# A change to a kernel

A Trainium2 kernel in raw Bass. Each change is traced through the code before it is run; then its result is given, and at the end why.

## The inputs

From the reference program:

~~~python
kernel_name = 'mk_conv_preact_d2_conv_nhwc768_r2_1bedc6'
~~~

The reference program's inputs, by name, type and shape:

~~~text
x: float32 [2, 48, 48, 384]
L0_conv_registers: float32 [16, 384]
L0_conv_qkv_w: float32 [1152, 384]
L0_conv_qkv_b: float32 [1152]
L0_conv_out_w: float32 [384, 384]
L0_conv_out_b: float32 [384]
L1_conv_router_w: float32 [4, 384]
L1_conv_router_b: float32 [4]
L1_conv_fc1_w: float32 [4, 96, 384]
L1_conv_fc1_b: float32 [4, 96]
L1_conv_fc2_w: float32 [4, 384, 96]
L1_conv_fc2_b: float32 [4, 384]
~~~

## The kernel

This version passes the check below. Parts that the changes do not touch are left out, as marked.

~~~python
# ... lines 1 to 7 stand in the diff
N = H * W
P = 128
KC = C // P
HEADS, DH = 4, 32
REGS = 16
WIN = 7
TR, TC = 8, 16
STRIPS, TPS = H // TR, W // TC
TILES = STRIPS * TPS
SN = TPS * P
RR, RC = TR + WIN - 1, TC + WIN - 1
RK = RR * RC
KEYS = RK + REGS
ROWS = (5, 5, 4)
LEN = (5 * RC, 5 * RC, 4 * RC + REGS)
AT = (0, 5 * RC, 10 * RC)
GROUPS, EPS = 32, 1e-5
WS = 16.0
SCORE = DH ** -0.5 / WS ** 2
EXPERTS, HID = 4, 96
LAST0 = H - TR - 3
PADROWS = LAST0 + RR - H
KPAD = PADROWS * W
STAGES = IMAGES * KC
GCH = 768
GN_STEPS = KC * (N // GCH)
def build(nc, x, wqkv, wo, fc1, fc2, rw, regs, qkb, bv, ob, fb1, fb2, rb, masks, gmat, ident, ident16, tri, out):
    ctx = ExitStack()
    with ctx:
        sb = lambda name, shape, dt=F32: ctx.enter_context(nc.sbuf_tensor(name, shape, dt))
        sem = lambda name: ctx.enter_context(nc.semaphore(name))
# ... lines 39 to 52 stand in the diff
        ID = sb("ID", [P, P])
        QT = sb("QT", [P, 2, 2, SN], F16)
        KT = sb("KT", [P, 2, 2, SN], F16)
        VT = sb("VT", [P, 2, TPS, P])
# ... lines 57 to 70 stand in the diff
        gs = cols["gs"].rearrange("p (c s) -> p c s", s=2)
        wraw = QS[:, 0:2 * 3 * KC * C].bitcast(F32)
        oraw = KS[:, 0:2 * KC * C].bitcast(F32)
        rraw = KS[:, 2 * KC * C:2 * KC * C + 2 * KC * REGS].bitcast(F32)
        vreg_sb = KS[:, 4096:4096 + 2 * C].bitcast(F32)
# ... lines 76 to 78 left out
        st6 = O32[:, :, :].rearrange("p t n -> p (t n)")[:, 0:KC * STRIPS * 6].rearrange("p (c s e) -> p c s e", c=KC, e=6)
# ... lines 80 to 83 left out
        f1raw = QS[:, 0:2 * KC * C].bitcast(F32)
        f2raw = QS[:, 2 * KC * C:4 * KC * C].bitcast(F32)
        rwraw = QS[:, 4 * KC * C:4 * KC * C + 2 * KC * EXPERTS].bitcast(F32)
        b2raw = QS[:, 4 * KC * C + 64:4 * KC * C + 64 + 2 * C].bitcast(F32)
        G2 = QS[:, 6 * KC * C:8 * KC * C].bitcast(F32).rearrange("p (k n) -> p k n", k=KC)
# ... lines 89 to 93 left out
        CX = k32[:, 4 * SN:4 * SN + 2 * C].rearrange("p (t n) -> p t n", t=2)
        r32 = k32[:, 6 * SN:]
# ... lines 96 to 107 left out
        CH = c16[:, 0:72].rearrange("p (t e) -> p t e", e=EXPERTS)
        CL = c16[:, 72:144].rearrange("p (t e) -> p t e", e=EXPERTS)
        CS = c16[:, 144:336].rearrange("p (t n) -> p t n", t=2)
        CT = c16[:, 336:336 + 2 * SN].rearrange("p (t n) -> p t n", t=2)
# ... lines 112 to 117 stand in the diff
        xh = lambda img, s, c, n0, n: XH[:, bass.ds(img * (2 * KC * N) + (s * KC + c) * N + n0, n)]
        S_BANK = lambda h: ps[:, h, :]
        T_BANK = lambda i: ps[:, 4 + i, :]
# ... lines 121 to 138 stand in the diff
            eng.wait_ge(sem, count)
        block = ctx.enter_context(nc.Block())
        def strip_walk(eng, st, body):
            t0, p0 = eng.snap(st * TILES), eng.snap(st * (TILES // 2))
            body(0, 0, t0, p0)
            with eng.Fori(0, 2) as m:
                t1, p1 = eng.snap(st * TILES + m * 6), eng.snap(st * (TILES // 2) + m * 3)
                body(1, m, t1, p1)
                body(2, m, t1, p1)
            t2, p2 = eng.snap(st * TILES), eng.snap(st * (TILES // 2))
            body(5, 0, t2, p2)
        def x_strip(img, a):
            base = X[:, :].rearrange("p (i k n) -> p i k n", i=IMAGES, k=KC)
            return base[:, bass.ds(img, 1), :, bass.ds(a * SN, SN)].rearrange("p i k n -> p (i k) n")
        def expert_walk(eng, img, hidden, result):
            def both(i, m, prior):
                n0 = eng.snap(img * STRIPS + m * 2)
# ... lines 156 to 159 left out
            with eng.Fori(0, 2) as m:
# ... lines 161 to 163 left out
            if result:
                result(5, eng.snap(img * STRIPS + 5), 5)
        ct_bank = ps[0:96, 5, 0:SN // 2].bitcast(F16)
        def flat(t, part):
            return t[:, part, :, :].rearrange("p k n -> p (k n)")
        def region_view(ap):
            return bass.AP(ap.tensor, ap.offset, [list(ap.ap[0]), [W, RR], [1, RC]])
        raster = lambda ap: ap.rearrange("p (b r c) -> p r b c", r=TR, b=TPS)
        @block.sync
        def _(sp):
            for img in range(IMAGES):
# ... lines 175 to 181 stand in the diff
                             zeros).then_inc(s["vpad"], 16)
            sp.wait_ge(s["vpad"], 32)
            sp.wait_ge(s["vr_sb"], 1)
# ... lines 185 to 240 stand in the diff
            for j in range(3):
                sp.dma_start(b2raw[DH * j:DH * j + EXPERTS, :], fb2).then_inc(s["b2_in"], 16)
            sp.dma_start(TRI.rearrange("p i j -> p (i j)"), tri).then_inc(s["tri_in"], 16)
            sp.dma_start(ID16, ident16).then_inc(s["id16_in"], 16)
            sp.dma_start(G2, gmat).then_inc(s["c2_in"], 16)
            with sp.Fori(0, IMAGES) as img:
                with sp.Fori(0, STRIPS) as a:
                    n = sp.snap(img * STRIPS + a)
                    sp.wait_ge(s["y_done"], n * KC + KC + CREDIT)
                    sp.dma_start(out[bass.ds(img, 1), :, :, bass.ds(a * SN, SN)].rearrange("i p k n -> (i p) k n"),
                                 x_strip(img, a)).then_inc(s["y_out"], 16)
# ... lines 252 to 258 stand in the diff
                                   (rb.partition_broadcast(P), cols["rb"], "b_in")):
                pool.dma_start(dst, src).then_inc(s[name], 16)
            def low_halves(img, n):
                for i in range(GN_STEPS):
                    c, n0 = divmod(i * GCH, N)
# ... lines 264 to 269 left out
            with pool.Fori(0, STAGES) as st:
                def split(i, m, tile0, pair0):
                    for b in range(TPS):
                        t = 3 * i + b
                        n0 = pool.snap(m * (2 * SN) + t * P)
                        counted(pool, s["norm"], done(tile0 + t))
                        hi, lo = OS[:, bass.ds(n0, P)], OS[:, bass.ds(n0 + N, P)]
                        nc.gpsimd.tensor_copy(hi, O32[:, t % 2, :]).then_inc(s["ohi"], 1)
                        pool.wait_ge(s["ohi"], tile0 + t + 1)
                        nc.gpsimd.tensor_tensor(lo, O32[:, t % 2, :], hi, ALU.subtract).then_inc(s["osplit"], 1)
                strip_walk(pool, st, split)
            pool.wait_ge(s["op_done"], STAGES * STRIPS + CREDIT)
            nc.gpsimd.memset(CS, 0.0).then_inc(s["csz"], 1)
            pool.wait_ge(s["csz"], 1)
            with pool.Fori(0, IMAGES) as img:
                low_halves(img, pool.snap(img + IMAGES))
                counted(pool, s["comb"], img + 1)
                with pool.Fori(0, STRIPS // 2) as m:
                    for i in range(2 * TPS):
                        tile = pool.snap(img * TILES + m * (2 * TPS) + i)
                        e0 = pool.snap(m * (2 * TPS * EXPERTS) + i * EXPERTS)
                        pool.wait_ge(s["cb_mm"], gone(tile))
                        one = lambda ap: ap.rearrange("p t e -> p (t e)")[:, bass.ds(e0, EXPERTS)]
                        nc.gpsimd.tensor_copy(CX[:, i % 2, :].rearrange("p (e h) -> p e h", e=EXPERTS),
                                              one(CB).unsqueeze(2).broadcast_to([P, EXPERTS, HID]))
                        for j, part in enumerate((CH, CL, CH)):
                            last = nc.gpsimd.tensor_copy(CS[:, i % 2, DH * j:DH * j + EXPERTS], one(part))
                        last.then_inc(s["cx_cs"], 1)
                        if i % TPS == TPS - 1:
                            for k in range(KC):
                                unit = pool.snap(img * (STRIPS * KC) + m * (2 * KC) + (i // TPS * KC + k))
                                pool.wait_ge(s["hf"], done(unit))
                                pool.wait_ge(s["hh"], unit + 1)
                                nc.gpsimd.tensor_tensor(HW[:, i // TPS, 1, k, :], HF[:, (i // TPS * 3 + k) % 2, :],
                                                        HW[:, i // TPS, 0, k, :], ALU.subtract).then_inc(s["hl"], 1)
        @block.vector
        def _(dve):
# ... lines 307 to 313 stand in the diff
                    k[0] += 1
                    ins.then_inc(s["chain"], 1)
                    counted(dve, s["chain"], base + k[0])
                return link, k
# ... lines 318 to 322 left out
            V.tensor_scalar(cols["qkb16"], cols["qkb"], WS, None, ALU.mult).then_inc(s["b16"], 1)
# ... lines 324 to 340 left out
            def group_norm(img, n, link):
# ... lines 342 to 349 left out
                V.tensor_tensor(mv[:, :, 1], mv[:, :, 1], cols["sq"], ALU.add).then_inc(s["gn_st"], 1)
                dve.wait_ge(s["gn_mm"], n + 1)
                link(V.tensor_copy(cols["gs"], ps[:, 7, 0:2 * KC]))
                link(V.tensor_tensor(cols["sq"], gs[:, :, 0], gs[:, :, 0], ALU.mult))
                V.scalar_tensor_tensor(out=cols["var"], in0=gs[:, :, 1], scalar=EPS, in1=cols["sq"],
                                       op0=ALU.add, op1=ALU.subtract).then_inc(s["gn_var"], 1)
                dve.wait_ge(s["gn_sd"], n + 1)
                link(V.reciprocal(cols["rstd"], cols["sd"]))
                V.scalar_tensor_tensor(out=cols["nb"], in0=gs[:, :, 0], scalar=-1.0, in1=cols["rstd"],
                                       op0=ALU.mult, op1=ALU.mult).then_inc(s["gn_par"], 1)
                dve.wait_ge(s["gn_par"], n + 1)
                for i in range(GN_STEPS):
                    c, n0 = divmod(i * GCH, N)
                    if not (isinstance(n, int) and n * GN_STEPS + i < 2):
                        dve.wait_ge(s["gn_lo"], n * GN_STEPS + max(i - 1, 0))
                    V.tensor_scalar(gtmp[:, i % 2, :], xs(img, c, n0, GCH), cols["rstd"][:, c:c + 1],
                                    cols["nb"][:, c:c + 1], ALU.mult, ALU.add).then_inc(s["gn_t"], 1)
            GN_LINKS = 6
            for img in range(IMAGES):
                link, k = chain(img * (GN_LINKS + 1))
                dve.wait_ge(s[f"x_in{img}"], 16 * KC)
                group_norm(img, img, link)
                dve.wait_ge(s["gn_hi"], GN_STEPS * (img + 1))
                dve.wait_ge(s["gn_t"], GN_STEPS * (img + 1))
                for c in range(KC):
# ... lines 375 to 391 stand in the diff
                dve.wait_ge(s["rbs"], tile0 + t + 1)
                dve.wait_ge(s["osplit"], gone(tile0 + t))
                V.tensor_tensor(O32[:, p, :], O_BANK(p)[:, 0:P], RB[:, p, :], ALU.mult).then_inc(s["norm"], 1)
            with dve.Fori(0, IMAGES) as img:
                with dve.Fori(0, KC) as g:
                    st = dve.snap(img * KC + g)
                    with dve.Fori(0, STRIPS // 2) as m:
                        for i in (0, 1):
# ... lines 400 to 431 stand in the diff
                                normalise(t - 1, tile0)
                    strip_walk(dve, st, step)
                    normalise(TILES - 1, dve.snap(st * TILES))
                    with dve.Fori(0, STRIPS // 2) as m:
                        for i in (0, 1):
                            n = dve.snap(st * STRIPS + m * 2 + i)
                            dve.wait_ge(s["op_mm"], n + 1)
                            for j in range(KC):
                                xj = xs(img, j, m * (2 * SN) + i * SN, SN)
                                last = V.scalar_tensor_tensor(out=xj, in0=ps[:, 3 * i + j, 0:SN], scalar=1 / WS, in1=xj,
                                                              op0=ALU.mult, op1=ALU.add)
                            last.then_inc(s["op_done"], 1)
            dve.wait_ge(s["op_done"], STAGES * STRIPS + CREDIT)
# ... lines 445 to 454 left out
            with dve.Fori(0, IMAGES) as img:
                link, k = chain(dve.snap(img * LINKS + BASE))
                group_norm(img, dve.snap(img + IMAGES), link)
                dve.wait_ge(s["lg_mm"], img * TILES + TILES)
# ... lines 459 to 464 left out
                pair = [P, TILES, EXPERTS, EXPERTS]
# ... lines 466 to 482 left out
                def weigh(i, n, a):
                    dve.wait_ge(s["cb_mm"], n * TPS + TPS + CREDIT)
                    for k_ in range(KC):
                        u, unit = (3 * i + k_) % 2, n * KC + k_
                        dve.wait_ge(s["ge"], done(unit))
                        dve.wait_ge(s["hl"], gone(unit))
                        V.tensor_tensor(HF[:, u, :], ps[:, 2 + k_, 0:SN], GE[:, u, :], ALU.mult).then_inc(s["hf"], 1)
                def result(i, n, a):
                    for j in range(KC):
                        xj = xs(img, j, a * SN, SN)
                        dve.wait_ge(s["y_mm"], n * KC + j + 1 + Y_CREDIT)
                        V.scalar_tensor_tensor(out=xj, in0=ps[:, 6 + (3 * i + j) % 2, 0:SN], scalar=1 / WS, in1=xj,
                                               op0=ALU.mult, op1=ALU.add).then_inc(s["y_done"], 1)
                expert_walk(dve, img, weigh, result)
        @block.scalar
        def _(act):
# ... lines 499 to 505 left out
            for g in range(KC):
                last = A(KR[:, 0, g, :], ps[:, 0, REGS * g:REGS * (g + 1)], ACT.Identity,
                         bias=cols["qkb16"][:, KC + g:KC + g + 1])
            last.then_inc(s["kr_hi"], 1)
            def group_norm(img, n):
                act.wait_ge(s["gn_var"], n + 1)
                A(cols["sd"], cols["var"], ACT.Sqrt).then_inc(s["gn_sd"], 1)
                act.wait_ge(s["gn_par"], n + 1)
                for i in range(GN_STEPS):
                    c, n0 = divmod(i * GCH, N)
                    A(xh(img, 0, c, n0, GCH), xs(img, c, n0, GCH), ACT.Identity, bias=cols["nb"][:, c:c + 1],
                      scale=cols["rstd"][:, c:c + 1]).then_inc(s["gn_hi"], 1)
# ... lines 518 to 530 stand in the diff
                act.wait_ge(s["pv"], done(tile0 + t))
                nc.scalar.copy(RB[:, t % 2, :], O_BANK(t % 2)[:, P:2 * P]).then_inc(s["rbs"], 1)
            with act.Fori(0, IMAGES) as img:
                with act.Fori(0, KC) as g:
                    st = act.snap(img * KC + g)
                    with act.Fori(0, STRIPS // 2) as m:
                        for i in (0, 1):
# ... lines 538 to 548 stand in the diff
                        for b in range(TPS):
                            t = 3 * i + b
                            exps(t, tile0, (0, 1))
                            keys_out(t, tile0, 0)
# ... lines 553 to 556 left out
                    strip_walk(act, st, step)
                    rb_out(TILES - 1, act.snap(st * TILES))
# ... lines 559 to 564 left out
            for j in range(3):
                last = A(B2[DH * j:DH * j + EXPERTS, :], b2raw[DH * j:DH * j + EXPERTS, :], ACT.Copy, scale=WS)
            last.then_inc(s["b2s"], 1)
            with act.Fori(0, IMAGES) as img:
                group_norm(img, act.snap(img + IMAGES))
                act.wait_ge(s["ex_in"], img + 1)
                A(EX, EX, ACT.Exp).then_inc(s["ex_out"], 1)
                def hidden(i, n, a):
                    for k_ in range(KC):
                        u, unit = (3 * i + k_) % 2, n * KC + k_
                        act.wait_ge(s["h_mm"], unit + 1)
# ... lines 576 to 582 stand in the diff
                        u, unit = (3 * i + k_) % 2, n * KC + k_
                        act.wait_ge(s["hf"], done(unit))
                        nc.scalar.copy(HW[:, i % 2, 0, k_, :], HF[:, u, :]).then_inc(s["hh"], 1)
                expert_walk(act, img, hidden, None)
        @block.tensor
        def _(pe):
            mm = nc.tensor.matmul
            def split_product(bank, lhsT, rhs, steps=KC, finish=True):
                for k in range(steps):
                    for n, (a, b) in enumerate(((0, 0), (0, 1), (1, 0))):
                        last = mm(bank, lhsT(a, k), rhs(b, k), start=(k == 0 and n == 0),
# ... lines 594 to 597 left out
            for g in range(KC):
                last = split_product(ps[:, 0, REGS * g:REGS * (g + 1)], lambda a, k: WQ[:, a, k, C + g * P:C + (g + 1) * P],
                                     lambda b, k: RG[:, b, k, :])
            last.then_inc(s["kr_mm"], 1)
            split_product(ps[0:REGS, 1, 0:C], lambda a, k: RG[:, a, k, :], lambda b, k: WQ[:, b, k, 2 * C:3 * C]
                          ).then_inc(s["vr_mm"], 1)
            def group_means(n, G):
                pe.wait_ge(s["gn_st"], n + 1)
                for j in range(KC):
                    for k in range(KC):
                        last = mm(ps[:, 7, 2 * j:2 * j + 2], G[:, k, j * P:(j + 1) * P], mv[:, k, :], start=(k == 0), stop=(k == KC - 1))
                last.then_inc(s["gn_mm"], 1)
            pe.wait_ge(s["c_in"], 16)
            for img in range(IMAGES):
                group_means(img, G)
            pe.wait_ge(s["kr_lo"], 1)
# ... lines 614 to 642 stand in the diff
                    for h in range(HEADS):
                        mm(O_BANK(p)[DH * h:DH * (h + 1), 0:P], VR[0:LEN[c], p, c, DH * h:DH * (h + 1)],
                           PT[0:LEN[c], p, h, c * P:(c + 1) * P], start=(c == 0), stop=(c == 2))
                nc.tensor.transpose(O_BANK(p)[:, P:2 * P], RX[:, p, :], ID[:, :]).then_inc(s["pv"], 1)
            with pe.Fori(0, IMAGES) as img:
                with pe.Fori(0, KC) as g:
                    st = pe.snap(img * KC + g)
                    counted(pe, s["gn_lo"], img * GN_STEPS + GN_STEPS)
                    counted(pe, s["op_done"], st * STRIPS + CREDIT)
                    with pe.Fori(0, STRIPS // 2) as m:
                        for i in (0, 1):
                            n = pe.snap(st * STRIPS + m * 2 + i)
                            x_ = lambda b, k: xh(img, b, k, m * (2 * SN) + i * SN, SN)
                            pe.wait_ge(s["q_lo"], gone(n))
                            split_product(ps[:, 3 * i, 0:SN], lambda a, k: WQ[:, a, k, bass.ds(g * P, P)], x_).then_inc(s["q_mm"], 1)
                            pe.wait_ge(s["k_lo"], gone(n))
                            split_product(ps[:, 3 * i + 1, 0:SN], lambda a, k: WQ[:, a, k, bass.ds(g * P + C, P)],
                                          lambda b, k: raster(x_(b, k))).then_inc(s["k_mm"], 1)
                            pe.wait_ge(s["v_sb"], gone(n))
                            for b_ in range(TPS):
                                last = split_product(ps[:, 3 * i + 2, P * b_:P * (b_ + 1)],
                                                     lambda a, k: xh(img, a, k, m * (2 * SN) + (i * SN + b_ * P), P),
                                                     lambda b, k: WQ[:, b, k, bass.ds(g * P + 2 * C, P)])
                            last.then_inc(s["v_mm"], 1)
# ... lines 667 to 681 stand in the diff
                            nxt = None
                            if t < TILES - 1:
                                a1 = i + (b + 1) // TPS
                                if a1 == 0 or a1 == 5:
                                    row0 = 0 if a1 == 0 else LAST0
# ... lines 687 to 696 stand in the diff
                    values(TILES - 1, pe.snap(st * TILES), pe.snap(st * (TILES // 2)))
                    counted(pe, s["osplit"], st * TILES + TILES + CREDIT)
                    with pe.Fori(0, STRIPS // 2) as m:
                        for i in (0, 1):
                            n = pe.snap(st * STRIPS + m * 2 + i)
                            pe.wait_ge(s["op_done"], gone(n))
                            for j in range(KC):
                                last = split_product(ps[:, 3 * i + j, 0:SN],
                                                     lambda a, k: WO[:, a, :, :].rearrange("p k n -> p (k n)")[:, bass.ds(g * C + j * P, P)],
                                                     lambda b, k: OS[:, bass.ds(m * (2 * SN) + (i * SN + b * N), SN)], steps=1)
                            last.then_inc(s["op_mm"], 1)
            pe.wait_ge(s["c2_in"], 16)
            pe.wait_ge(s["op_done"], STAGES * STRIPS + CREDIT)
            pe.wait_ge(s["flo"], 4)
            pe.wait_ge(s["id16_in"], 16)
            with pe.Fori(0, IMAGES) as img:
                pe.wait_ge(s["y_done"], img * (STRIPS * KC) + CREDIT)
                group_means(pe.snap(img + IMAGES), G2)
                counted(pe, s["gn_lo"], img * GN_STEPS + (IMAGES + 1) * GN_STEPS)
                with pe.Fori(0, TILES) as t:
                    last = split_product(ps[:, 7, bass.ds(t * EXPERTS, EXPERTS)], lambda a, k: xh(img, a, k, t * P, P),
                                         lambda b, k: RWs[:, b, k, :])
                    last.then_inc(s["lg_mm"], 1)
                def hidden(i, n, a):
                    for b in range(TPS):
                        t = 3 * i + b
# ... lines 723 to 729 stand in the diff
                    a_ = a
                    for k_ in range(KC):
                        u = (3 * i + k_) % 2
                        pe.wait_ge(s["ge"], gone(n * KC + k_))
                        split_product(ps[:, u, 0:SN], lambda a, k: W1[:, a, k, k_ * P:(k_ + 1) * P],
                                      lambda b, k: xh(img, b, k, a_ * SN, SN)).then_inc(s["h_mm"], 1)
# ... lines 736 to 742 stand in the diff
                        split_product(bank, lambda a, k: W2[:, a, k, j * P:(j + 1) * P],
                                      lambda b, k: HW[:, i % 2, b, k, :], finish=False)
# ... lines 745 to 751 stand in the diff
        w = np.clip(q - WIN // 2, 0, size - WIN)[:, None]
        k = start + np.arange(region)[None, :]
        return (k >= w) & (k < w + WIN)
    rows = [near(H, TR, RR, 0, 0), near(H, TR, RR, TR, TR - 3), near(H, TR, RR, H - TR, LAST0)]
    cols = [near(W, TC, RC, TC * b, 13 * b) for b in range(TPS)]
    out = np.zeros((9, P, KEYS), np.float32)
    for a in range(3):
# ... lines 759 to 768 stand in the diff
    def rows(w):
        w = np.asarray(w)
        return np.ascontiguousarray(w.reshape(-1, P, w.shape[-1]).transpose(1, 0, 2))
# ... lines 772 to 774 left out
    def column(b):
        return np.ascontiguousarray(np.asarray(b).reshape(-1, P).T)
    x = np.asarray(x)
    xc = x.reshape(IMAGES, STRIPS, TR, TPS, TC, KC, P).transpose(0, 6, 5, 1, 3, 2, 4).reshape(IMAGES, P, KC, N)
    qkv_b = np.asarray(L0_conv_qkv_b)
    group = np.arange(C) // (C // GROUPS)
    gmat = (group[:, None] == group[None, :]).astype(np.float32) / np.float32(C // GROUPS)
    tri = np.broadcast_to(np.tril(np.ones((EXPERTS, EXPERTS), np.float32), -1).reshape(1, -1), (P, EXPERTS ** 2))
    arrays = {
        "x": np.ascontiguousarray(xc),
        "wqkv": flat(np.asarray(L0_conv_qkv_w).T), "wo": flat(np.asarray(L0_conv_out_w).T),
# ... lines 786 to 802 left out
~~~

## The check

Each version is built for the chip and then run in the instruction-level simulator with its race detector on. The run must end, and the outputs must be finite and agree with the reference within bounds. A version can fail by a data race, a semaphore race, a deadlock, NaN or inf, wrong values, a read of memory that it has not written, or a refusal by the build. The simulator fills memory that was never written with NaN and refuses most reads of bytes that still belong to an earlier tile.

## Change 1, to the kernel above

~~~diff
--- before.py
+++ after.py
@@ -1,7 +1,7 @@
 import concourse.bass as bass
 import concourse.mybir as mybir
 from contextlib import ExitStack
-F32, F16, BF16 = mybir.dt.float32, mybir.dt.float16, mybir.dt.bfloat16
+F32, F16, BF16, U16 = mybir.dt.float32, mybir.dt.float16, mybir.dt.bfloat16, mybir.dt.uint16
 ALU, ACT = mybir.AluOpType, mybir.ActivationFunctionType
 AX = mybir.AxisListType.X
 IMAGES, H, W, C = 2, 48, 48, 384
@@ -39,14 +39,15 @@
         X = sb("X", [P, IMAGES * KC * N])
         XH = sb("XH", [P, IMAGES * 2 * KC * N], F16)
         QS = sb("QS", [P, HEADS * N], F16)
-        KS = sb("KS", [P, HEADS * (N + REGS) + KPAD], F16)
+        KS = sb("KS", [P, HEADS * N + KPAD], F16)
+        KRS = sb("KRS", [P, HEADS, KC, REGS], F16)
         WQ = sb("WQ", [P, 2, KC, 3 * C], F16)
         WO = sb("WO", [P, 2, KC, C], F16)
         OS = sb("OS", [P, 2 * N], F16)
         PT = sb("PT", [P, 2, HEADS, C])
         PR = sb("PR", [P, 2, KEYS])
         VR = sb("VR", [P, 2, 3, P])
-        MK = sb("MK", [P, 2, KEYS], BF16)
+        MK = sb("MK", [P, 2, TPS, KEYS], U16)
         O32 = sb("O32", [P, 2, P])
         RB = sb("RB", [P, 2, P])
         RX = sb("RX", [P, 2, P])
@@ -57,14 +58,14 @@
         BV = sb("BV", [P, C])
         KR = sb("KR", [P, 2, KC, REGS], F16)
         RG = sb("RG", [P, 2, KC, REGS], F16)
-        SM = sb("SM", [P, 160])
+        SM = sb("SM", [P, 116])
         ps = ctx.enter_context(nc.psum_tensor("ps", [P, 8, 512], F32))
         cols, at = {}, 0
         for name, n in (("qkb", 6), ("qkb16", 6), ("ob", 3), ("fb1", 3), ("rb", 4), ("mv", 6), ("sq", 3),
-                        ("gs", 6), ("var", 3), ("sd", 3), ("rstd", 3), ("nb", 3), ("negm", 8), ("rs", 8), ("credit", 16)):
+                        ("gs", 6), ("var", 3), ("sd", 3), ("rstd", 3), ("nb", 3), ("negm", 8), ("rs", 8), ("credit", 48)):
             cols[name] = SM[:, at:at + n]
             at += n
-        assert at <= 160
+        assert at <= 116
         negm = cols["negm"].rearrange("p (t h) -> p t h", t=2)
         rs = cols["rs"].rearrange("p (t h) -> p t h", t=2)
         mv = cols["mv"].rearrange("p (c s) -> p c s", s=2)
@@ -112,6 +113,8 @@
         ID16 = c16[:, 336 + 2 * SN:336 + 2 * SN + P]
         vscr = nc.dram_tensor("vscr", [N + PADROWS * W, P], F32, kind="Internal").ap()
         vrscr = nc.dram_tensor("vrscr", [REGS, C], F32, kind="Internal").ap()
+        qkscr = nc.dram_tensor("qkscr", [2, 2, P, N], F16, kind="Internal").ap()
+        krscr = nc.dram_tensor("krscr", [2, P, KC * REGS], F16, kind="Internal").ap()
         v_rows = vscr.rearrange("(r c) d -> r c d", c=W)
         v_tiles = vscr[0:N, :].rearrange("(a r b c) d -> a b r c d", r=TR, b=TPS, c=TC)
         xs = lambda img, c, n0, n: X[:, bass.ds(img * (KC * N) + c * N + n0, n)]
@@ -121,18 +124,19 @@
         O_BANK = lambda i: ps[:, 6 + i, :]
         names = """w_in wo_in r_in c_in b_in id_in whi wlo wohi wolo rhi rlo b16 kr_mm kr_hi kr_lo vr_mm vr_sb vr_out
             x_in0 x_in1 chain gn_st gn_mm gn_var gn_sd gn_par gn_hi gn_t gn_lo
-            q_mm k_mm v_mm q_hi k_hi q_lo k_lo v_sb kreg_in vreg_in pv norm ohi osplit rinv rbs op_mm op_done
+            q_mm k_mm v_mm q_hi k_hi q_lo k_lo v_sb q_in k_in kr_out krs_in vreg_in m_inner m_first m_next m_last pv norm ohi osplit rinv rbs op_mm op_done
             f_in fhi flo b2_in b2z b2s tri_in id16_in lg_mm ex_in ex_out comb csz cx_cs cb_mm ct_sb kpad vpad c2_in
             h_mm ge hf hh hl y_mm y_done y_out""".split()
         s = {n: sem(n) for n in names}
-        q_in, k_in, v_out, m_in, v_in = ([sem(f"{n}{i}") for i in (0, 1)] for n in ("q_in", "k_in", "v_out", "m_in", "v_in"))
+        q_out, k_out, v_out, v_in = ([sem(f"{n}{i}") for i in (0, 1)] for n in ("q_out", "k_out", "v_out", "v_in"))
         s_mm, ttr, exd, trd, evd = ([sem(f"{n}{h}") for h in range(HEADS)] for n in ("s_mm", "ttr", "exd", "trd", "evd"))
         CREDIT = 2
         credited = [s[n] for n in ("q_lo", "k_lo", "v_sb", "pv", "norm", "osplit", "op_done", "cb_mm", "ge", "hf", "hl",
-                                   "y_done")] + [ttr[3]]
+                                   "y_done", "q_in", "k_in", "ct_sb")] + [ttr[3]] + q_out + k_out + v_out + v_in + s_mm + exd + trd + evd
         gone = lambda n: n + 1
         done = lambda n: n + 1 + CREDIT
-        Y_CREDIT = KC
+        start = lambda n: n + CREDIT
+        Y_CREDIT = 2 * KC
         def counted(eng, sem, count, least=1):
             count = eng.to_reg(count)
             eng.wait_ge(sem, least)
@@ -175,7 +179,7 @@
                 for c in range(KC):
                     sp.dma_start(xs(img, c, 0, N), x[img, :, c, :]).then_inc(s[f"x_in{img}"], 16)
             sp.wait_ge(s["kpad"], 1)
-            zeros = KS[:, HEADS * (N + REGS):].bitcast(F32)
+            zeros = KS[:, HEADS * N:].bitcast(F32)
             half = KPAD // 2
             for i in (0, 1):
                 sp.dma_start(vscr[N + half * i:N + half * (i + 1), :].rearrange("r d -> (r d)").rearrange("(p n) -> p n", p=P),
@@ -185,56 +189,73 @@
             sp.dma_start(vrscr, vreg_sb[0:REGS, :]).then_inc(s["vr_out"], 16)
             sp.wait_ge(s["vr_out"], 16)
             sp.wait_ge(s["kr_lo"], 1)
+            sp.dma_start(krscr.rearrange("s p n -> p s n"), KR[:, :, :, :].rearrange("p s k r -> p s (k r)")).then_inc(s["kr_out"], 16)
+            sp.wait_ge(s["kr_out"], 16)
+            for j, part in enumerate((0, 1, 0)):
+                sp.dma_start(KRS[DH * j:DH * (j + 1), :, :, :].rearrange("d h k r -> d h (k r)"),
+                             krscr[part].rearrange("(h d) n -> d h n", d=DH)).then_inc(s["krs_in"], 16)
+            sp.dma_start(MK[:, 0, :, :], masks[TPS:2 * TPS].rearrange("b p n -> p b n")).then_inc(s["m_inner"], 16)
             with sp.Fori(0, IMAGES) as img:
                 with sp.Fori(0, KC) as g:
                     st = sp.snap(img * KC + g)
+                    sp.wait_ge(ttr[3], st * TILES + CREDIT)
+                    sp.dma_start(MK[:, 1, :, :], masks[0:TPS].rearrange("b p n -> p b n")).then_inc(s["m_first"], 16)
                     sp.wait_ge(s["pv"], st * TILES + CREDIT)
                     for i in (0, 1):
                         sp.dma_start(VR[4 * RC:4 * RC + REGS, i, 2, :], vrscr[:, bass.ds(g * P, P)]).then_inc(s["vreg_in"], 16)
-                        sp.wait_ge(v_in[i], st * (TILES // 2 * 48))
+                        counted(sp, v_in[i], st * (TILES // 2 * 48) + CREDIT)
                     for h in range(HEADS):
-                        sp.wait_ge(s_mm[h], st * TILES)
-                    for j, part in enumerate((0, 1, 0)):
-                        for h in range(HEADS):
-                            sp.dma_start(KS[DH * j:DH * (j + 1), h * (N + REGS) + N:(h + 1) * (N + REGS)],
-                                         KR[DH * h:DH * (h + 1), part, :, :].rearrange("p k r -> p (k r)")[:, bass.ds(g * REGS, REGS)]
-                                         ).then_inc(s["kreg_in"], 16)
-                    with sp.Fori(0, STRIPS // 2) as m:
+                        sp.wait_ge(s_mm[h], st * TILES + CREDIT)
+                    def pair(m):
+                        use = sp.snap(st * (STRIPS // 2) + m)
+                        sp.wait_ge(s["q_in"], use * 48 + CREDIT)
+                        sp.wait_ge(s["k_in"], use * 48 + CREDIT)
                         for i in (0, 1):
-                            a = sp.snap(m * 2 + i)
                             n = sp.snap(st * STRIPS + m * 2 + i)
-                            counted(sp, s["q_hi"], n + 1)
-                            sp.wait_ge(s["q_lo"], done(n))
-                            for j, part in enumerate((0, 0, 1)):
-                                for h in range(HEADS):
-                                    sp.dma_start(QS[DH * j:DH * (j + 1), bass.ds(a * SN + h * N, SN)],
-                                                 QT[DH * h:DH * (h + 1), i, part, :]).then_inc(q_in[i], 16)
-                            counted(sp, s["k_hi"], n + 1)
-                            sp.wait_ge(s["k_lo"], done(n))
-                            for j, part in enumerate((0, 1, 0)):
-                                for h in range(HEADS):
-                                    sp.dma_start(KS[DH * j:DH * (j + 1), bass.ds(a * SN + h * (N + REGS), SN)],
-                                                 KT[DH * h:DH * (h + 1), i, part, :]).then_inc(k_in[i], 16)
-                            sp.wait_ge(s["v_sb"], done(n))
+                            for q, (stage, name, full, moved) in enumerate(((QT, "q", q_out, s["q_lo"]), (KT, "k", k_out, s["k_lo"]))):
+                                counted(sp, s[name + "_hi"], n + 1)
+                                counted(sp, moved, done(n))
+                                sp.dma_start(qkscr[q].rearrange("s p n -> p s n")[:, :, bass.ds(m * (2 * SN) + i * SN, SN)],
+                                             stage[:, i, :, :]).then_inc(full[i], 16)
+                            counted(sp, s["v_sb"], done(n))
                             for b in range(TPS):
-                                sp.dma_start(v_tiles[bass.ds(a, 1), b].rearrange("a r c d -> (a r) c d"),
+                                sp.dma_start(v_tiles[bass.ds(m * 2 + i, 1), b].rearrange("a r c d -> (a r) c d"),
                                              VT[:, i, b, :]).then_inc(v_out[i], 16)
-                    for i in (0, 1):
-                        counted(sp, v_out[i], st * (STRIPS // 2 * 48) + STRIPS // 2 * 48, STRIPS // 2 * 48)
-                    def region(i, m, tile0, pair0):
+                        for q, (stack, full, name, parts) in enumerate(((QS, q_out, "q_in", (0, 0, 1)), (KS, k_out, "k_in", (0, 1, 0)))):
+                            for i in (0, 1):
+                                counted(sp, full[i], use * 16 + 16 + CREDIT, 16)
+                            for j, part in enumerate(parts):
+                                sp.dma_start(stack[DH * j:DH * (j + 1), 0:HEADS * N].rearrange("d (h n) -> d h n", h=HEADS)[
+                                                 :, :, bass.ds(m * (2 * SN), 2 * SN)],
+                                             qkscr[q, part].rearrange("(h d) n -> d h n", d=DH)[:, :, bass.ds(m * (2 * SN), 2 * SN)]
+                                             ).then_inc(s[name], 16)
+                        for i in (0, 1):
+                            counted(sp, v_out[i], use * 48 + 48 + CREDIT, 48)
+                    def region(t, row0, tile0):
+                        sp.wait_ge(s["pv"], gone(tile0 + t))
+                        x0 = 13 * (t % TPS)
+                        for c in range(3):
+                            sp.dma_start(VR[0:ROWS[c] * RC, t % 2, c, :],
+                                         v_rows[bass.ds(row0 + 5 * c, ROWS[c]), x0:x0 + RC, :]).then_inc(v_in[t % 2], 16)
+                    def regions(i, m, tile0, pair0):
                         row0 = 0 if i == 0 else LAST0 if i == 5 else sp.snap(m * (2 * TR) + (i * TR - 3))
-                        kind = 0 if i == 0 else 2 if i == 5 else 1
                         for b in range(TPS):
-                            t = 3 * i + b
-                            sp.wait_ge(ttr[3], gone(tile0 + t))
-                            sp.dma_start(MK[:, t % 2, :], masks[TPS * kind + b]).then_inc(m_in[t % 2], 16)
-                            sp.wait_ge(s["pv"], gone(tile0 + t))
-                            for c in range(3):
-                                sp.dma_start(VR[0:ROWS[c] * RC, t % 2, c, :],
-                                             v_rows[bass.ds(row0 + 5 * c, ROWS[c]), 13 * b:13 * b + RC, :]
-                                             ).then_inc(v_in[t % 2], 16)
-                    strip_walk(sp, st, region)
-            sp.wait_ge(s_mm[3], STAGES * TILES)
+                            t = TPS * i + b
+                            if t >= 2:
+                                region(t, row0, tile0)
+                        if i == 1:
+                            sp.wait_ge(ttr[3], done(tile0 + TPS))
+                            sp.dma_start(MK[:, 1, 0, :], masks[bass.ds(m * TPS + TPS, 1)].rearrange("a p n -> (a p) n")).then_inc(s["m_next"], 16)
+                        if i == 0:
+                            sp.wait_ge(ttr[3], done(tile0 + (TPS - 1)))
+                            sp.dma_start(MK[:, 1, 1:TPS, :], masks[2 * TPS + 1:3 * TPS].rearrange("b p n -> p b n")).then_inc(s["m_last"], 16)
+                    with sp.Fori(0, STRIPS // 2 - 1) as m:
+                        pair(m)
+                    for t in (0, 1):
+                        region(t, 0, sp.snap(st * TILES))
+                    pair(STRIPS // 2 - 1)
+                    strip_walk(sp, st, regions)
+            sp.wait_ge(s_mm[3], STAGES * TILES + CREDIT)
             sp.wait_ge(s["op_done"], STAGES * STRIPS + CREDIT)
             for src, dst in ((fc1, f1raw), (fc2, f2raw), (rw, rwraw)):
                 sp.dma_start(dst, src).then_inc(s["f_in"], 16)
@@ -252,7 +273,7 @@
             sp.wait_ge(s["y_out"], 16 * IMAGES * STRIPS)
         @block.gpsimd
         def _(pool):
-            nc.gpsimd.memset(KS[:, HEADS * (N + REGS):], 0.0).then_inc(s["kpad"], 1)
+            nc.gpsimd.memset(KS[:, HEADS * N:], 0.0).then_inc(s["kpad"], 1)
             for src, dst, name in ((wqkv, wraw, "w_in"), (regs, rraw, "r_in"), (gmat, G, "c_in"), (wo, oraw, "wo_in"),
                                    (ident, ID[:, :], "id_in"), (bv.partition_broadcast(P), BV[:, :], "b_in"),
                                    (qkb, cols["qkb"], "b_in"), (ob, cols["ob"], "b_in"), (fb1, cols["fb1"], "b_in"),
@@ -307,7 +328,7 @@
             V = nc.vector
             for i, x_ in enumerate(credited):
                 V.memset(cols["credit"][:, i:i + 1], 0.0).then_inc(x_, CREDIT)
-            V.memset(cols["credit"][:, 15:16], 0.0).then_inc(s["y_mm"], Y_CREDIT)
+            V.memset(cols["credit"][:, 47:48], 0.0).then_inc(s["y_mm"], Y_CREDIT)
             def chain(base):
                 k = [0]
                 def link(ins):
@@ -375,17 +396,15 @@
                     last = V.tensor_scalar(xs(img, c, 0, N), xs(img, c, 0, N), cols["ob"][:, c:c + 1], None, ALU.add)
                 link(last)
                 assert k[0] == GN_LINKS + 1
-            def maxima(t, tile0, pair0, heads):
+            def maxima(t, tile0, mask, heads):
                 p = t % 2
                 for h in heads:
-                    counted(dve, s_mm[h], tile0 + t + 1)
-                    if h == 0:
-                        counted(dve, m_in[p], (pair0 + t // 2 + 1) * 16, 16)
-                    V.tensor_tensor_reduce(out=S_BANK(h)[:, 0:KEYS], in0=S_BANK(h)[:, 0:KEYS], in1=MK[:, p, :],
+                    counted(dve, s_mm[h], done(tile0 + t))
+                    V.tensor_tensor_reduce(out=S_BANK(h)[:, 0:KEYS], in0=S_BANK(h)[:, 0:KEYS], in1=mask.bitcast(BF16),
                                            scale=-SCORE, scalar=3e38, op0=ALU.add, op1=ALU.min,
                                            accum_out=negm[:, p, h:h + 1]).then_inc(ttr[h], 1)
             def keys_out(t, tile0, h):
-                dve.wait_ge(trd[h], tile0 + t + 1)
+                dve.wait_ge(trd[h], done(tile0 + t))
                 V.tensor_copy(PT[:, t % 2, h, :], T_BANK(h % 2)[:, 0:C]).then_inc(evd[h], 1)
             def normalise(t, tile0):
                 p = t % 2
@@ -400,32 +419,40 @@
                             n = dve.snap(st * STRIPS + m * 2 + i)
                             use = dve.snap(st * (STRIPS // 2) + m)
                             dve.wait_ge(s["q_hi"], n + 1)
-                            dve.wait_ge(q_in[i], use * (16 * 12))
+                            dve.wait_ge(q_out[i], use * 16 + CREDIT)
                             V.scalar_tensor_tensor(out=QT[:, i, 1, :], in0=ps[:, 3 * i, 0:SN],
                                                    scalar=cols["qkb16"][:, bass.ds(g, 1)], in1=QT[:, i, 0, :],
                                                    op0=ALU.add, op1=ALU.subtract).then_inc(s["q_lo"], 1)
                             dve.wait_ge(s["k_hi"], n + 1)
-                            dve.wait_ge(k_in[i], use * (16 * 12))
+                            dve.wait_ge(k_out[i], use * 16 + CREDIT)
                             V.scalar_tensor_tensor(out=KT[:, i, 1, :], in0=ps[:, 3 * i + 1, 0:SN],
                                                    scalar=cols["qkb16"][:, bass.ds(g + KC, 1)], in1=KT[:, i, 0, :],
                                                    op0=ALU.add, op1=ALU.subtract).then_inc(s["k_lo"], 1)
                             dve.wait_ge(s["v_mm"], n + 1)
-                            dve.wait_ge(v_out[i], use * (16 * TPS))
+                            dve.wait_ge(v_out[i], use * 48 + CREDIT)
                             V.scalar_tensor_tensor(out=VT[:, i, :, :], in0=ps[:, 3 * i + 2, 0:SN].rearrange("p (b n) -> p b n", b=TPS),
                                                    scalar=1 / WS, in1=BV[:, bass.ds(g * P, P)].unsqueeze(1).broadcast_to([P, TPS, P]),
                                                    op0=ALU.mult, op1=ALU.add).then_inc(s["v_sb"], 1)
-                    maxima(0, dve.snap(st * TILES), dve.snap(st * (TILES // 2)), range(HEADS))
+                    dve.wait_ge(s["m_inner"], 16)
+                    dve.wait_ge(s["m_first"], st * 16 + 16)
+                    maxima(0, dve.snap(st * TILES), MK[:, 1, 0, :], range(HEADS))
                     def step(i, m, tile0, pair0):
                         for b in range(TPS):
                             t = 3 * i + b
                             more = t < TILES - 1
+                            a1, b1 = divmod(t + 1, TPS)
+                            mask = MK[:, 0 if a1 in (1, 2) else 1, b1, :]
+                            if a1 == 3:
+                                dve.wait_ge(s["m_next"], st * 32 + m * 16 + 16)
+                            elif t == TILES - TPS:
+                                dve.wait_ge(s["m_last"], st * 16 + 16)
                             if more:
-                                maxima(t + 1, tile0, pair0, (0, 1))
+                                maxima(t + 1, tile0, mask, (0, 1))
                             keys_out(t, tile0, 1)
                             if more:
-                                maxima(t + 1, tile0, pair0, (2, 3))
+                                maxima(t + 1, tile0, mask, (2, 3))
                             keys_out(t, tile0, 3)
-                            dve.wait_ge(exd[3], tile0 + t + 1)
+                            dve.wait_ge(exd[3], done(tile0 + t))
                             V.reciprocal(RX[:, t % 2, :].rearrange("p (h d) -> p h d", h=HEADS),
                                          rs[:, t % 2, :].unsqueeze(2).broadcast_to([P, HEADS, DH])).then_inc(s["rinv"], 1)
                             if t:
@@ -518,13 +545,13 @@
             for img in range(IMAGES):
                 group_norm(img, img)
             def keys_out(t, tile0, h):
-                act.wait_ge(trd[h], tile0 + t + 1)
+                act.wait_ge(trd[h], done(tile0 + t))
                 nc.scalar.copy(PT[:, t % 2, h, :], T_BANK(h % 2)[:, 0:C]).then_inc(evd[h], 1)
             def exps(t, tile0, heads):
                 p = t % 2
                 for h in heads:
                     act.wait_ge(ttr[h], tile0 + t + 1 + (CREDIT if h == 3 else 0))
-                    act.wait_ge(trd[(h + 2) % 4], tile0 + t + (1 if h >= 2 else 0))
+                    act.wait_ge(trd[(h + 2) % 4], start(tile0 + t + (1 if h >= 2 else 0)))
                     A(PR[:, h % 2, :], S_BANK(h)[:, 0:KEYS], ACT.Exp, bias=negm[:, p, h:h + 1], scale=-1.0,
                       accum_out=rs[:, p, h:h + 1]).then_inc(exd[h], 1)
             def rb_out(t, tile0):
@@ -538,11 +565,11 @@
                             n = act.snap(st * STRIPS + m * 2 + i)
                             use = act.snap(st * (STRIPS // 2) + m)
                             counted(act, s["q_mm"], n + 1)
-                            act.wait_ge(q_in[i], use * (16 * 12))
+                            act.wait_ge(q_out[i], use * 16 + CREDIT)
                             A(QT[:, i, 0, :], ps[:, 3 * i, 0:SN], ACT.Identity, bias=cols["qkb16"][:, bass.ds(g, 1)]
                               ).then_inc(s["q_hi"], 1)
                             counted(act, s["k_mm"], n + 1)
-                            act.wait_ge(k_in[i], use * (16 * 12))
+                            act.wait_ge(k_out[i], use * 16 + CREDIT)
                             A(KT[:, i, 0, :], ps[:, 3 * i + 1, 0:SN], ACT.Identity,
                               bias=cols["qkb16"][:, bass.ds(g + KC, 1)]).then_inc(s["k_hi"], 1)
                     def step(i, m, tile0, pair0):
@@ -576,7 +603,7 @@
                         act.wait_ge(s["hf"], gone(unit))
                         A(GE[:, u, :], ps[:, u, 0:SN], ACT.Gelu, bias=cols["fb1"][:, k_:k_ + 1], scale=1 / WS
                           ).then_inc(s["ge"], 1)
-                    act.wait_ge(s["y_mm"], n * KC)
+                    act.wait_ge(s["y_mm"], n * KC + KC)
                     act.wait_ge(s["cb_mm"], n * TPS + TPS + CREDIT)
                     nc.scalar.copy(CT[0:96, i % 2, :], ct_bank).then_inc(s["ct_sb"], 1)
                     for k_ in range(KC):
@@ -614,29 +641,29 @@
             pe.wait_ge(s["vr_sb"], 1)
             pe.wait_ge(s["wolo"], 1)
             pe.wait_ge(s["id_in"], 16)
-            def scores(t, m, tile0, h, row0, b):
-                pe.wait_ge(exd[h], tile0 + t)
+            def scores(t, m, tile0, g, h, row0, b):
+                pe.wait_ge(exd[h], start(tile0 + t))
                 q = QS[0:96, bass.ds(m * (2 * SN) + (h * N + t * P), P)]
-                k0 = h * (N + REGS) + 13 * b
+                k0 = h * N + 13 * b
                 span = (RR - 1) * W + RC
                 if isinstance(row0, int):
                     base = KS[0:96, k0 + row0 * W:k0 + row0 * W + span]
                 else:
                     base = KS[0:96, bass.ds(row0 * W + k0, span)]
                 mm(S_BANK(h)[:, 0:RK], q, region_view(base), start=True, stop=True)
-                mm(S_BANK(h)[:, RK:KEYS], q, KS[0:96, h * (N + REGS) + N:(h + 1) * (N + REGS)], start=True, stop=True
+                mm(S_BANK(h)[:, RK:KEYS], q, KRS[0:96, h, :, :].rearrange("p k r -> p (k r)")[:, bass.ds(g * REGS, REGS)], start=True, stop=True
                    ).then_inc(s_mm[h], 1)
             def transposes(t, tile0, h):
-                pe.wait_ge(exd[h], tile0 + t + 1)
-                pe.wait_ge(evd[(h + 2) % 4], tile0 + t + (1 if h >= 2 else 0))
+                pe.wait_ge(exd[h], done(tile0 + t))
+                pe.wait_ge(evd[(h + 2) % 4], start(tile0 + t + (1 if h >= 2 else 0)))
                 for c in range(3):
                     last = nc.tensor.transpose(T_BANK(h % 2)[0:LEN[c], c * P:(c + 1) * P], PR[:, h % 2, AT[c]:AT[c] + LEN[c]], ID[:, :])
                 last.then_inc(trd[h], 1)
             def values(t, tile0, pair0):
                 p = t % 2
                 for h in range(HEADS):
-                    pe.wait_ge(evd[h], tile0 + t + 1)
-                pe.wait_ge(v_in[p], (pair0 + t // 2 + 1) * 48)
+                    pe.wait_ge(evd[h], done(tile0 + t))
+                pe.wait_ge(v_in[p], start((pair0 + t // 2 + 1) * 48))
                 pe.wait_ge(s["norm"], gone(tile0 + t))
                 pe.wait_ge(s["rinv"], tile0 + t + 1)
                 for c in range(3):
@@ -667,15 +694,14 @@
                     strips = pe.snap(st * STRIPS + STRIPS + CREDIT)
                     for name in ("q_lo", "k_lo", "v_sb"):
                         pe.wait_ge(s[name], strips)
-                    for i in (0, 1):
-                        pe.wait_ge(q_in[i], st * (3 * 192) + 3 * 192)
-                        pe.wait_ge(k_in[i], st * (3 * 192) + 3 * 192)
-                    pe.wait_ge(s["kreg_in"], st * 192 + 192)
+                    for name in ("q_in", "k_in"):
+                        pe.wait_ge(s[name], st * (3 * 48) + (2 * 48 + CREDIT))
+                    pe.wait_ge(s["krs_in"], 48)
                     pe.wait_ge(s["vreg_in"], st * 32 + 32)
                     pe.wait_ge(s["kpad"], 1)
                     pe.wait_ge(s["gn_lo"], IMAGES * GN_STEPS)
                     for h in range(HEADS):
-                        scores(0, 0, pe.snap(st * TILES), h, 0, 0)
+                        scores(0, 0, pe.snap(st * TILES), g, h, 0, 0)
                     def step(i, m, tile0, pair0):
                         for b in range(TPS):
                             t = 3 * i + b
@@ -687,10 +713,13 @@
                                 else:
                                     row0 = pe.snap(m * (2 * TR) + (a1 * TR - 3)) if not isinstance(m, int) else a1 * TR - 3
                                 nxt = (row0, (b + 1) % TPS)
+                            if i == 2 and b == 0:
+                                for name in ("q_in", "k_in"):
+                                    pe.wait_ge(s[name], st * (3 * 48) + (3 * 48 + CREDIT))
                             for h in range(HEADS):
                                 transposes(t, tile0, h)
                                 if nxt:
-                                    scores(t + 1, m, tile0, h, *nxt)
+                                    scores(t + 1, m, tile0, g, h, *nxt)
                                 if h == 1 and t:
                                     values(t - 1, tile0, pair0)
                     strip_walk(pe, st, step)
@@ -723,7 +752,7 @@
                         pe.wait_ge(s["cx_cs"], n * TPS + b + 1)
                         if b == 0:
                             pe.wait_ge(s["hf"], n * KC + CREDIT)
-                            pe.wait_ge(s["ct_sb"], n)
+                            pe.wait_ge(s["ct_sb"], start(n))
                         for j in range(KC):
                             nc.tensor.transpose(ps[:, 2 + j, b * P:(b + 1) * P], CX[:, t % 2, j * P:(j + 1) * P], ID[:, :])
                         nc.tensor.transpose(ct_bank[:, b * P:(b + 1) * P], CS[:, t % 2, :], ID16).then_inc(s["cb_mm"], 1)
@@ -736,7 +765,7 @@
                 def result(i, n, a):
                     pe.wait_ge(s["hl"], n * KC + KC + CREDIT)
                     pe.wait_ge(s["hh"], n * KC + KC)
-                    pe.wait_ge(s["ct_sb"], n + 1)
+                    pe.wait_ge(s["ct_sb"], done(n))
                     for j in range(KC):
                         bank = ps[:, 6 + (3 * i + j) % 2, 0:SN]
                         pe.wait_ge(s["y_done"], gone(n * KC + j))
@@ -745,7 +774,6 @@
                         mm(bank, B2[0:96, j * P:(j + 1) * P], CT[0:96, i % 2, :], start=False, stop=True).then_inc(s["y_mm"], 1)
                 expert_walk(pe, img, hidden, result)
 def tile_masks():
-    import ml_dtypes
     import numpy as np
     def near(size, tile, region, first, start):
         q = first + np.arange(tile)
@@ -759,10 +787,9 @@
         for b in range(3):
             ok = rows[a][:, None, :, None] & cols[b][None, :, None, :]
             out[3 * a + b, :, :RK] = np.where(ok.reshape(P, RK), 0.0, -1e30)
-    return out.astype(ml_dtypes.bfloat16)
+    return (out.view(np.uint32) >> 16).astype(np.uint16)
 def kernel(x, L0_conv_registers, L0_conv_qkv_w, L0_conv_qkv_b, L0_conv_out_w, L0_conv_out_b, L1_conv_router_w,
            L1_conv_router_b, L1_conv_fc1_w, L1_conv_fc1_b, L1_conv_fc2_w, L1_conv_fc2_b):
-    import ml_dtypes
     import numpy as np
     import concourse.bacc as bacc
     from concourse.bass_utils import run_bass_kernel_spmd
~~~

### Trace

1. The hunks in order.
- U16 is added. KS loses its 64 register columns and KRS holds them. MK becomes [P,2,3,324] U16. SM shrinks to 116 columns.
- DRAM scratches qkscr and krscr are added.
- Semaphores: q_out and k_out replace the paired q_in and k_in; q_in and k_in become single; m_* and kr*_ names are new. CREDIT spreads to many more, and Y_CREDIT becomes 6.
- SP stage loop: Q and K go through DRAM by strip pair; the first two V regions are issued before the last pair; masks are loaded by kind.
- gpsimd, vector, scalar and tensor follow with new counts, mask slots and KRS.
- `tile_masks` returns uint16, and the ml_dtypes imports go.

2. Space, in bytes per partition.
- X 55296, XH 55296, QS 18432.
- KS 2·(9216+144)=18720, KRS 384, WQ 13824, WO 4608, OS 9216.
- PT 12288, PR 2592, VR 3072, MK 2·3·324·2=3888, O32+RB+RX 3072, ID 512.
- QT+KT 6144, VT 3072, BV 1536, KR+RG 384, SM 464.
- The sum is 212800. The Trainium skill's SBUF page gives about 208 KiB usable, 212992. Rounding MK and SM up to 32 bytes gives 212832, so it fits, but barely. SM columns: 113 of 116 are used. The list `credited` has 40 entries, below column 47.

3. Do aliases of KS survive its shrinking by 64 halves? `vreg_sb` ends at 4864, and `zeros` is now 9216..9360, 72 fp32 per partition; half = 72 rows of 128 = 128·72, which matches. `r32 = k32[:, 6 * SN:]` feeds left-out lines 96 to 107, so its slack is not visible and gets no finding.

4. Register keys. SP waits `kr_lo`, writes krscr as [s,p,(k r)], waits `kr_out` 16, then loads KRS partitions 32j+d, head h from krscr[part] row 32h+d. Parts (0,1,0) are those of the old copy. PE waits `krs_in` 48 = 3·16 and reads columns g·16..g·16+15 of head h. All 96 partitions are written first.

5. Stage 0, pair m=0. SP waits `q_in` ≥ 2 and gets the credit. For i=0, n=0: `q_hi` ≥ 1, `q_lo` ≥ 3, then QT[:,0] goes to qkscr[0] columns 0..383. i=1 fills 384..767. `q_out[i]` must reach 0+16+2=18, credit plus a whole DMA, before the three stack loads read columns 0..767. The preliminary `least` of 16 can pass at 2+14, but the exact wait on 18 follows it. For m=1 SP waits `q_in` ≥ 50, so all loads of pair 0 have landed; m=2 waits 98. In stage 1, use=3 and the wait is 146, so no scratch column is overwritten under a read.

6. Can QT be overwritten while its store runs? ACT waits `q_out[i]` ≥ use·16+2 before QT[:,i,0] and DVE does so before QT[:,i,1]. Use 1 needs 18, the store of use 0 complete. KT is the same with `k_out`. VT needs use·48+2, three stores. These waits close it, and no engine needs a later SP step to release them.

7. PE now starts after two of three pairs: `st * (3 * 48) + (2 * 48 + CREDIT)` = 98. Strips 0 to 3, rows 0..31, are present. Which scores need row 32? Strip 2 has row0=13 and ends at 26. Strip 3 has row0=21 and ends at 34. Its first scores are issued at i=2, b=2, m=0. The wait for 146 stands at i=2, b=0, ahead of it. Before that, the Q tiles are in strips 0 to 2. Strip 5 reads rows 37..50: for heads 0 to 2 these run into the next head's rows 0..2, finite and masked by -1e30; for head 3 the span ends at 6912+26+50·48+22=9360, exactly the zeroed pad. The mask closes the moved neighbour.

8. Reuse of QS and KS: stage 1 waits `s_mm[h]` ≥ 18+2 for every head before its pairs. The increment sits on the second matmul, and the skill's TensorE page states that matmuls complete in program order, so all earlier reads are done.

9. Early V regions. Tiles 0 and 1 read vscr rows 0..13, written by pair 0, whose `v_out[i]` ≥ 50 was waited. pair(2) meanwhile writes rows 32..47, disjoint. Later regions follow its `v_out` waits. For VR slots, `pv` ≥ tile+1 means tile t−2 has finished. `v_in[p]` for PE at tile 0 is 48+2; at tile 17 of stage 0, 9·48+2=434. The next stage's vscr writes wait for `v_in` 434 on both slots.

10. Masks. MK[:,0] holds kind 1 throughout. MK[:,1] starts as kind 0.
- Tiles 0..2 use slot 1. Tile 3: a1=1, slot 0.
- t=8: a1=3, slot (1,0). With m=0 it holds masks[3], strip 3 b0; with m=1 masks[6], strip 5 b0. Waits are 16, then 32, matching two DMAs per stage.
- t=15, 16: slots (1,1) and (1,2), filled from masks[7:9], after `m_last` 16.
Are they overwritten too early? `m_last` waits `ttr[3]` ≥ 2+3 = tiles 0..2 read. `m_next` at m=0 waits through tile 3, and at m=1 through tile 9, the previous reader of (1,0). `m_first` waits for all tiles of the stage before. No slot loses a reader.

11. Could SP and DVE wait in a ring? At i=1 SP has issued V for tiles 3..5, then needs maxima of tile 3, whose scores PE issues at step 2 using V only through tile 1. For m=1 it needs tile 9, whose mask was issued in m=0. At i=0 SP needs tile 2 only. No ring appears.

12. exd, trd, evd and s_mm start at 2, and every printed wait adds `start`, `done` or `CREDIT`. Scores of tile 0 wait exd ≥ 2 and of tile 1 ≥ 3. ACT at h=0, tile 0 waits trd[2] ≥ 2, at h=2 trd[0] ≥ 3. Each DMA semaphore's credit precedes its first DMA: SP waits it directly for q_in, k_in and v_in; for q_out, k_out and v_out it waits q_lo, k_lo and v_sb, DVE increments after the credit. With Y_CREDIT 6, ACT waits y_mm ≥ 3n+3, so n−1 strips are finished and CT[i%2] is free as with the old pair of constants. PE's `ct_sb` waits become n+2 and n+3, shifted by the same 2.

13. Types. masks is uint16 by `out.view(np.uint32) >> 16`, MK is U16, and the read is `mask.bitcast(BF16)`: equal bits, 2 bytes each. The tensor's declaration is in left-out lines 786 to 802, which must take the array's type.

14. Weighing. No printed step leaves an access unordered or a count short. The riskiest new access is the early score read of KS before the third pair lands; the wait at `if i == 2 and b == 0:` covers it, since row 32 is first touched at strip 3. The residual risk is in the tight space and the unseen r32 layout. The forecast is a pass.

Verdict before the run: it passes the check (chance of passing: 77 in 100).

### Result

The version failed with a semaphore race.

~~~text
SemaphoreRace: SP (I-218) waits for semaphore $182 q_out0 >= 16, which can be met part-way through SP (I-144) (incremented it to 18): on hardware the wait may pass before all of it has landed.
~~~

## Trying a fix

Step 5 already looked at this wait: `least` of 16 on `q_out0`, with DVE's credit of 2, can pass at 2+14 of the DMA that brings it to 18. The exact wait behind it does not excuse it. `k_out` shares the line, and `v_out` has 48 against 50. Each `least` must include `CREDIT`.

~~~diff
--- before.py
+++ after.py
@@ -224,5 +224,5 @@
                         for q, (stack, full, name, parts) in enumerate(((QS, q_out, "q_in", (0, 0, 1)), (KS, k_out, "k_in", (0, 1, 0)))):
                             for i in (0, 1):
-                                counted(sp, full[i], use * 16 + 16 + CREDIT, 16)
+                                counted(sp, full[i], use * 16 + 16 + CREDIT, 16 + CREDIT)
                             for j, part in enumerate(parts):
                                 sp.dma_start(stack[DH * j:DH * (j + 1), 0:HEADS * N].rearrange("d (h n) -> d h n", h=HEADS)[
@@ -231,5 +231,5 @@
                                              ).then_inc(s[name], 16)
                         for i in (0, 1):
-                            counted(sp, v_out[i], use * 48 + 48 + CREDIT, 48)
+                            counted(sp, v_out[i], use * 48 + 48 + CREDIT, 48 + CREDIT)
                     def region(t, row0, tile0):
                         sp.wait_ge(s["pv"], gone(tile0 + t))
~~~

At use 0 the preliminary waits become 18 and 50, the same as the exact ones, so each counts whole DMAs. At later uses SP has already waited for those values before issuing more, so the new increments come after the counted ones. No wait exceeds a count that is reached, and no space changes. The remaining risk is a later race that this early stop hid, such as the credited waits of the stage loop or the layout in left-out lines. Chance of passing: 82 in 100.

The patched version passed the check.

The run confirms that first waits of 18 and 50 satisfy the detector; `v_out` was not tested alone, and the patched version was not run on a chip. The patch only quiets the check: the exact waits of 18 and 50 already followed with nothing issued between, so SP's loads are gated as before. "Each `least` must include `CREDIT`" is a cure for these two calls, not a must; `v_in`'s default of 1 is covered by the credit.

## Why change 1 failed

Where a DMA in flight can meet a wait, the wait's value must not fall inside that DMA's increments: it has to be within the credit, or equal the credit plus whole DMAs. The message reports a wait for 16 that falls inside the DMA that brings the count to 18, and the Trainium skill's DMA page agrees that only the full increment means that the data landed. Before the change `v_out` had no credit and the `least` of SP's wait on it was 144, which is nine whole DMAs. The exact wait already gated the stack loads, so by this reasoning no stale read follows on a chip (not run).

The trace in hindsight. Step 5 saw the early pass and closed it: "but the exact wait on 18 follows it." That argument covers the data, not the check. The stated check fails a version for a semaphore race as such, and the message judges the first wait by itself. The assumption that a harmless early wait is not reported was never tested.

The removed line showed the contrast: `counted(sp, v_out[i], st * (STRIPS // 2 * 48) + STRIPS // 2 * 48, STRIPS // 2 * 48)` had its `least` on a whole number of DMAs, on a semaphore without credit. Adding the credit moved the boundaries to 16k+2, and `least` did not follow.

Step 9 recorded `v_out[i]` ≥ 50 and never visited its `least` of 48. Step 12 checked exact counts and skipped the `least` arguments, so step 14's "or a count short" does not hold for the first waits.

To carry over. When a starting credit is added to a semaphore that DMAs increment, check that every wait on it that a DMA in flight can meet, preliminary thresholds included, is at most the credit (as the default `least` of 1 on `v_in` is) or equals credit plus whole DMAs; a later exact wait does not excuse an earlier one that falls mid-DMA in this race detector.
